# A change to a kernel

A Trainium2 kernel in raw Bass. Each change is traced through the code before it is run; then its result is given, and at the end why.

## The inputs

From the reference program:

~~~python
kernel_name = 'mk_perceiver_d2_seqx_r8_c82c2b'
~~~

The reference program's inputs, by name, type and shape:

~~~text
x: float32 [128, 32, 128]
ctx_768: float32 [128, 257, 96]
L0_xattn_Wq: float32 [128, 1024]
L0_xattn_Wk: float32 [96, 1024]
L0_xattn_Wv: float32 [96, 1024]
L0_xattn_Wo: float32 [1024, 128]
L0_xattn_bo: float32 [128]
L0_attn_Wq: float32 [128, 16, 64]
L0_attn_Wk: float32 [128, 16, 64]
L0_attn_Wv: float32 [128, 16, 64]
L0_attn_Wo: float32 [16, 64, 128]
L0_attn_proj: float32 [64, 64]
L0_attn_W1: float32 [128, 512]
L0_attn_b1: float32 [512]
L0_attn_W2: float32 [512, 128]
L0_attn_b2: float32 [128]
L0_attn_ln1_g: float32 [128]
L0_attn_ln1_b: float32 [128]
L0_attn_ln2_g: float32 [128]
L0_attn_ln2_b: float32 [128]
L0_ffn_gate_w: float32 [8, 128]
L0_ffn_w1: float32 [8, 128, 128]
L0_ffn_b1: float32 [8, 128]
L0_ffn_w2: float32 [8, 128, 128]
L0_ffn_b2: float32 [8, 128]
L0_ffn_w3: float32 [8, 128, 128]
L0_ffn_b3: float32 [8, 128]
L0_ffn_sw1: float32 [256, 128]
L0_ffn_sw2: float32 [256, 128]
L0_ffn_sw3: float32 [128, 256]
L1_xattn_q_w: float32 [128, 128]
L1_xattn_q_b: float32 [128]
L1_xattn_kv_w: float32 [96, 256]
L1_xattn_kv_b: float32 [256]
L1_xattn_proj_w: float32 [128, 128]
L1_xattn_proj_b: float32 [128]
L1_attn_Wq: float32 [128, 128]
L1_attn_Wk: float32 [128, 128]
L1_attn_Wv: float32 [128, 128]
L1_attn_Wo: float32 [128, 128]
L1_attn_bo: float32 [128]
L1_ffn_gate_w: float32 [32, 128]
L1_ffn_expert_gate: float32 [32, 64, 128]
L1_ffn_expert_up: float32 [32, 64, 128]
L1_ffn_expert_down: float32 [32, 128, 64]
L1_ffn_shared_gate_w: float32 [64, 128]
L1_ffn_shared_up_w: float32 [64, 128]
L1_ffn_shared_down_w: float32 [128, 64]
~~~

## The kernel

This version passes the check below. Parts that the changes do not touch are left out, as marked.

~~~python
from contextlib import ExitStack
import numpy as np
import concourse.bass as bass
from concourse import mybir
F32 = mybir.dt.float32
F32R = mybir.dt.float32r
ACT = mybir.ActivationFunctionType
ALU = mybir.AluOpType
AX = mybir.AxisListType
B, N, D = 128, 32, 128
P = 128
T = B * N // P
SEQ = P // N
C, CA = 96, 97
NK = 257
H = 16
HG = 4
DH0 = 64
DH1 = D // H
EPS_LN = 1e-5
# ... lines 21 to 25 left out
def at(ap, t):
    return ap[:, bass.ds(t, 1), :].rearrange("p t n -> p (t n)")
class Chain:
    def __init__(self, eng, sem, per_tile):
        self.eng, self.sem, self.per, self.base, self.n = eng, sem, per_tile, 0, 0
    def tile(self, t):
        self.base, self.n = t * self.per, 0
    def done(self, ins):
        self.n += 1
        ins.then_inc(self.sem, 1)
        self.eng.wait_ge(self.sem, self.base + self.n)
    def end(self):
        assert self.n == self.per, (self.n, self.per)
# ... lines 39 to 41 left out
        sb = lambda n, s: ctx.enter_context(nc.sbuf_tensor(n, s, F32))
        self.x = sb("x", [P, T, D])
        self.stats = sb("stats", [P, T, 6])
        self.mean = sb("mean", [P, T])
# ... lines 46 to 48 left out
        self.rstd = sb("rstd", [P, T])
        self.ident = sb("ident", [P, P])
        self.sems = []
        self.ps = ctx.enter_context(nc.psum_tensor("ps", [P, 8, 512], F32))
    def sem(self, name):
        self.sems.append(self.nc.alloc_semaphore(name))
        return self.sems[-1]
# ... lines 56 to 59 left out
def add_to_x_and_count(nc, k, chain, t, psum, bias, xs=None):
    xt = at(k.x, t)
    chain.done(nc.vector.tensor_tensor(xt, psum, xt, ALU.add))
    chain.done(nc.vector.tensor_tensor(xt, xt, bias, ALU.add))
    nc.vector.nop(nofuse=True)
    return nc.vector.bn_stats(at(k.stats, t), xt)
def rstd_dve(nc, k, dve, ln, eps):
    col = lambda n: k.stats[:, :, n:n + 1].rearrange("p t o -> p (t o)")
    h = k.half
    nc.vector.tensor_tensor(h[:, 0, :], col(1), col(4), ALU.add)
    nc.vector.tensor_tensor(h[:, 1, :], col(1), col(4), ALU.subtract)
    nc.vector.tensor_tensor(h[:, 2, :], col(2), col(5), ALU.add).then_inc(ln, 1)
    dve.wait_ge(ln, 1)
    nc.vector.tensor_scalar(k.mean[:, :], h[:, 0, :], 0.5, None, ALU.mult)
    nc.vector.tensor_tensor(h[:, 3, :], h[:, 1, :], h[:, 1, :], ALU.mult)
    nc.vector.tensor_scalar(h[:, 4, :], h[:, 2, :], 1.0 / D, eps, ALU.mult, ALU.add).then_inc(ln, 1)
    dve.wait_ge(ln, 2)
    nc.vector.scalar_tensor_tensor(k.var_eps[:, :], h[:, 3, :], 0.25, h[:, 4, :], ALU.mult, ALU.add).then_inc(ln, 1)
    dve.wait_ge(ln, 4)
    nc.vector.reciprocal(k.rstd[:, :], k.std[:, :]).then_inc(ln, 1)
    dve.wait_ge(ln, 5)
# ... lines 81 to 83 left out
def normalise(nc, k, out, t):
    return nc.vector.tensor_scalar(out, at(k.x, t), k.mean[:, bass.ds(t, 1)], k.rstd[:, bass.ds(t, 1)],
                                   ALU.subtract, ALU.mult)
def split(nc, dve, hi, lo, src, count, n):
    nc.vector.tensor_copy(hi, src).then_inc(count, 1)
    dve.wait_ge(count, n + 1)
    return nc.vector.tensor_tensor(lo, src, hi.bitcast(F32), ALU.subtract)
# ... lines 91 to 94 left out
def stage_xattn(nc, k, name, w, ctx_t, ctx_k, ctx_l, last_mask, scratch, next_loads,
                x_dram=None, ident=None):
    first = name == "l0"
    with ExitStack() as ctx:
        sb = lambda n, s: ctx.enter_context(nc.sbuf_tensor(f"{name}_{n}", s, F32))
        sem = lambda n: k.sem(f"{name}_{n}")
# ... lines 101 to 103 left out
        bo = sb("bo", [P, D])
        W = sb("W", [B, H, D])
        w_in = sem("w_in")
        ps = k.ps
        with ExitStack() as prep:
            psb = lambda n, s: prep.enter_context(nc.sbuf_tensor(f"{name}_{n}", s, F32))
            psem = lambda n: k.sem(f"{name}_{n}")
            made = psem("made")
            moved = psem("moved")
# ... lines 113 to 122 left out
                hm, qb = psb("hm", [P, H]), psb("qb", [P, 1])
# ... lines 124 to 222 left out
        xn = sb("xn", [P, D])
        xnT = sb("xnT", [P, P])
# ... lines 225 to 227 left out
        den = sb("den", [P, 2, HG])
        rden = sb("rden", [P, 2, HG])
        pT = sb("pT", [P, 2, HG * P])
# ... lines 231 to 236 left out
        S_B, T_B, A_B, O_B = 0, 4, 6, 7
        ln, xn_ok, xt_mm, xt_sb = sem("ln"), sem("xn_ok"), sem("xt_mm"), sem("xt_sb")
        q_mm, q_sb, s_mm, nm_ok = sem("q_mm"), sem("q_sb"), sem("s_mm"), sem("nm_ok")
        exp_ok, norm_ok, t_mm = sem("exp_ok"), sem("norm_ok"), sem("t_mm")
        pt_a, pt_v, o_mm, o_sb = sem("pt_a"), sem("pt_v"), sem("o_mm"), sem("o_sb")
        out_mm, x_ok, steps, last_ok = sem("out_mm"), sem("x_ok"), sem("steps"), sem("last_ok")
# ... lines 243 to 246 left out
        def tiles(eng, tile):
            tile(0, 0, 1, first=True)
            with eng.Fori(0, (T - 4) // 2) as i:
                tile(2 * i + 1, 1, i + 2)
                tile(2 * i + 2, 0, i + 2)
            tile(T - 3, 1, T // 2)
            tile(T - 2, 0, T // 2, x_after=False)
            tile(T - 1, 1, None, x_after=False, last=True)
# ... lines 255 to 280 left out
        def _(pe):
# ... lines 282 to 289 left out
            def scores(b, j, after):
                for hg in range(HG):
                    if after is not None:
                        pe.wait_ge(exp_ok, 4 * after + hg + 1)
                    last_i = nc.tensor.matmul(ps[:, S_B + hg, 0:NK], q1[:, j, hg, b, :],
                                              ctxT[:, j, b * NK:b * NK + NK], start=True, stop=True)
                    if hg % 2:
                        last_i.then_inc(s_mm, 1)
# ... lines 298 to 361 left out
        def _(dve):
# ... lines 363 to 374 left out
            def divide(u, b):
                par = b % 2
                dve.wait_ge(exp_ok, 4 * u + 4)
                chain.done(nc.vector.reciprocal(rden[:, par, :], den[:, par, :]))
                nc.vector.tensor_tensor(last_p[:, HG * b:HG * b + HG], probs[:, par, :, NK - 1], rden[:, par, :],
                                        ALU.mult)
                for hg in range(HG):
                    pr = probs[:, par, hg, 0:NK - 1]
                    last_i = nc.vector.tensor_scalar(pr, pr, rden[:, par, hg:hg + 1], None, ALU.mult)
                last_i.then_inc(norm_ok, 1)
            def residual(t):
                dve.wait_ge(out_mm, t + 1)
                add_to_x_and_count(nc, k, chain, t, ps[:, A_B, 0:D], bo[:, :]).then_inc(x_ok, 1)
# ... lines 388 to 427 left out
        def _(act):
# ... lines 429 to 431 left out
            def exps(u, par):
                for hg in range(HG):
                    if hg % 2 == 0:
                        act.wait_ge(nm_ok, 2 * u + hg // 2 + 1)
                    nc.scalar.activation(probs[:, par, hg, :], ps[:, S_B + hg, 0:NK], ACT.Exp,
                                         bias=nmax[:, par, hg:hg + 1], accum_out=den[:, par, hg:hg + 1]
                                         ).then_inc(exp_ok, 1)
            def tile(t, j, fills, first=False, x_after=True, last=False):
                for b in range(SEQ):
                    u = 4 * t + b
                    if b < SEQ - 1 or not last:
                        exps(u + 1, (b + 1) % 2)
                    act.wait_ge(t_mm, u + 1)
                    nc.scalar.copy(pT[:, 0, :], ps[:, T_B, :]).then_inc(pt_a, 1)
                    act.wait_ge(o_mm, u + 1)
                    nc.scalar.copy(oT[:, j, :, b, :], ps[0:CA, O_B, :].rearrange("c (h n) -> c h n", h=H)
                                   ).then_inc(o_sb, 1)
                    if b == SEQ - 2 and x_after:
                        turned(t + 2)
# ... lines 451 to 459 left out
def performer_weights(nc, ctx, w):
    sizes = {"wqT": [P, H // 2, D], "wkT": [P, H // 2, D], "projT": [P, DH0], "wq": [P, H * DH0], "wk": [P, H * DH0],
# ... lines 462 to 466 left out
    bufs = {n: ctx.enter_context(nc.sbuf_tensor(f"enc_{n}", size, F32)) for n, size in sizes.items()}
    return bufs, [(bufs[n], w[n]) for n in sizes]
def stage_performer(nc, k, bufs):
    HALF = 8 * DH0
    dn = float(DH0) ** -0.25
    with ExitStack() as ctx:
        sb = lambda n, s: ctx.enter_context(nc.sbuf_tensor(f"enc_{n}", s, F32))
        ps = k.ps
# ... lines 475 to 478 left out
        with ExitStack() as att:
            sb = lambda n, s: att.enter_context(nc.sbuf_tensor(f"enc_{n}", s, F32))
            sem = lambda n: k.sem(f"enc_{n}")
            wq, wk, wv, wo, blocks, mask = [bufs[n] for n in ("wq", "wk", "wv", "wo", "blocks", "mask")]
# ... lines 483 to 486 left out
            with ExitStack() as prep:
                psb = lambda n, s: prep.enter_context(nc.sbuf_tensor(f"enc_{n}", s, F32))
# ... lines 489 to 495 left out
                made, moved, ln = psem("made"), psem("moved"), psem("ln_a")
                xn_ok, xt_mm, xt_sb = psem("xn_ok_a"), psem("xt_mm_a"), psem("xt_sb_a")
                d_mm, max_ok, steps, fin = psem("d_mm"), psem("max_ok"), psem("steps_a"), psem("fin")
                block = prep.enter_context(nc.Block())
                @block.tensor
                def _(pe):
# ... lines 502 to 509 left out
                    def turn(g, j):
                        pe.wait_ge(xn_ok, g + 1)
                        for n in range(4):
                            last = nc.tensor.transpose(ps[:, 4 + j, n * P:n * P + P], xn4[:, j, n, :], k.ident[:, :])
                        last.then_inc(xt_mm, 1)
# ... lines 515 to 539 left out
                def _(dve):
# ... lines 541 to 545 left out
                    def normal(g, j):
                        for n in range(4):
                            last = normalise(nc, k, xn4[:, j, n, :], 4 * g + n)
                        last.then_inc(xn_ok, 1)
# ... lines 550 to 587 left out
            xn, xr = sb("xn", [P, D]), sb("xr", [P, D])
            xnT = sb("xnT", [P, P])
# ... lines 590 to 594 left out
            va = sb("va", [P, H, DH0 + 1])
            sm = sb("sm", [P, 4, 512])
            at_sb, atT = sb("at", [P, 1024]), sb("atT", [P, 1024])
            diag, mx, cc = sb("diag", [P, H]), sb("mx", [P, H]), sb("cc", [P, H])
# ... lines 599 to 685 left out
            def _(pe):
# ... lines 687 to 690 left out
                def step(t, front=True, x_after=True):
# ... lines 692 to 710 left out
            def _(act):
# ... lines 712 to 730 left out
                def step(t, fr=True, x_after=True):
                    act.wait_ge(qt_mm, t + 1)
                    nc.scalar.activation(qfT[:, :], both(RA), ACT.Copy, bias=EPS_KERN).then_inc(qt_ok, 1)
                    if fr:
                        for part in range(4):
                            front(t + 1, part)
                    act.wait_ge(at_mm, t + 1)
                    nc.scalar.copy(atT[:, :], both(RB)).then_inc(atT_ok, 1)
                    if fr:
                        front(t + 1, 4)
                    if x_after:
                        x_next(t + 2)
# ... lines 743 to 751 left out
            def _(dve):
# ... lines 753 to 774 left out
                def divide(t, half):
                    dve.wait_ge(o_mm, 2 * t + half + 1)
                    pair = (RB, RA)[half]
                    for par in range(2):
                        src = ps[:, pair + par, 0:260].rearrange("p (n e) -> p n e", e=65)
# ... lines 780 to 782 left out
                    for par in range(2):
                        src = ps[:, pair + par, 0:260].rearrange("p (n e) -> p n e", e=65)
# ... lines 785 to 789 left out
                def residual(t):
                    normalise(nc, k, xr[:, :], t).then_inc(xr_ok, 1)
                    dve.wait_ge(xr_ok, t + 1)
                    dve.wait_ge(wo_mm, t + 1)
                    nc.vector.tensor_tensor(at(res, t), ps[:, RA, 0:D], xr[:, :], ALU.add).then_inc(res_ok, 1)
                    dve.wait_ge(res_ok, t + 2)
                    nc.vector.nop(nofuse=True)
                    nc.vector.bn_stats(at(k.stats, t), at(res, t))
# ... lines 798 to 800 left out
                def step(t, fr=True, x_after=True):
                    if fr:
                        parts(t + 1)
                    mask_s(t, 0)
                    mask_s(t, 1)
                    if fr:
                        front_q(t + 1)
                    if x_after:
                        dve.wait_ge(xt_mm, t + 2)
                        x_norm(t + 2)
                    divide(t, 0)
                    divide(t, 1)
                    residual(t)
# ... lines 814 to 830 left out
        with ExitStack() as net:
# ... lines 832 to 840 left out
            ln, n1, n2, o1_ok = sem("ln"), sem("n1"), sem("n2"), sem("o1_ok")
# ... lines 842 to 845 left out
            def _(pe):
                def turn(t, j):
                    pe.wait_ge(stage_ok, t + 1)
                    nc.tensor.transpose(ps[:, 0, 0:P], staged[:, j, :], k.ident[:, :]).then_inc(tr_mm, 1)
# ... lines 850 to 876 left out
            def _(dve):
# ... lines 878 to 894 left out
                def count(t):
                    dve.wait_ge(y_ok, t + 1)
                    nc.vector.nop(nofuse=True)
                    nc.vector.bn_stats(at(k.stats, t), at(res, t))
# ... lines 899 to 915 left out
            def _(act):
                rstd_act(nc, k, act, ln)
                def turn(t):
                    act.wait_ge(tr_mm, t + 1)
                    nc.scalar.copy(o1T[:, :], ps[:, 0, 0:P]).then_inc(tr_ok, 1)
                def expo(t, j):
                    act.wait_ge(z_ok, t + 1)
                    nc.scalar.activation(ez[:, :], z[:, j, :], ACT.Exp).then_inc(e_ok, 1)
# ... lines 924 to 961 left out
        with ExitStack() as end:
            sem = lambda n: k.sem(f"fin_{n}")
            centred = end.enter_context(nc.sbuf_tensor("fin_centred", [P, 2, D], F32))
            ln, sub, st = sem("ln"), sem("sub"), sem("st")
# ... lines 966 to 970 left out
            def _(dve):
# ... lines 972 to 975 left out
                def add(t, j):
# ... lines 977 to 979 left out
                def count(t):
                    dve.wait_ge(st, t + 1)
                    nc.vector.nop(nofuse=True)
                    nc.vector.bn_stats(at(k.stats, t), at(k.x, t))
# ... lines 984 to 994 left out
def ranked_mask(nc, dve, count, s, gt, eq, lower, mask, n, keep, base):
    shape = [P, T, n, n]
# ... lines 997 to 1008 left out
def router_logits(nc, k, ctx, name, gate, gate_in, n_experts, logits, sb, sem):
    xn, xnT = sb("xn_r", [P, 2, D]), sb("xnT_r", [P, 2, P])
    xn_ok, xt_mm, xt_sb, lg_mm = sem("xn_ok_r"), sem("xt_mm_r"), sem("xt_sb_r"), sem("lg_mm")
    ps = k.ps
# ... lines 1013 to 1035 left out
def stage_moe0(nc, k, w):
    ED = E0 * D
    with ExitStack() as ctx:
        sb = lambda n, s: ctx.enter_context(nc.sbuf_tensor(f"m0_{n}", s, F32))
        ps = k.ps
# ... lines 1041 to 1047 left out
        with ExitStack() as r:
            rsb = lambda n, s: r.enter_context(nc.sbuf_tensor(f"m0_{n}", s, F32))
            rsem = lambda n: k.sem(f"m0_{n}")
            gate, lower = rsb("gate", [P, E0]), rsb("lower", [P, E0, E0])
            lg, mx = rsb("lg", [P, T, E0]), rsb("mx", [P, T])
            gt, eq = rsb("gt", [P, T, E0, E0]), rsb("eq", [P, T, E0, E0])
            g_in, w_in, ln, st, ex = rsem("g_in"), rsem("w_in"), rsem("ln"), rsem("st"), rsem("ex")
# ... lines 1055 to 1097 left out
        with ExitStack() as m:
            sb = lambda n, s: m.enter_context(nc.sbuf_tensor(f"m0_{n}", s, F32))
            sem = lambda n: k.sem(f"m0_{n}")
            xn, xnT = sb("xn", [P, D]), sb("xnT", [P, P])
# ... lines 1102 to 1107 left out
            H1, X3, HT, UP, XT = 0, 2, 4, 6, 7
# ... lines 1109 to 1113 left out
            def _(pe):
                def turn(t):
                    pe.wait_ge(xn_ok, t + 1)
                    nc.tensor.transpose(ps[:, XT, 0:P], xn[:, :], k.ident[:, :]).then_inc(xt_mm, 1)
# ... lines 1118 to 1127 left out
                def step(t, nxt=True):
                    pe.wait_ge(x_ok, t + 1)
# ... lines 1130 to 1137 left out
                    if nxt:
                        pe.wait_ge(xt_sb, t + 2)
# ... lines 1140 to 1156 left out
                pe.wait_ge(xt_sb, 1)
# ... lines 1158 to 1164 left out
            def _(act):
                def turn(t):
                    act.wait_ge(xt_mm, t + 1)
                    nc.scalar.copy(xnT[:, :], ps[:, XT, 0:P]).then_inc(xt_sb, 1)
# ... lines 1169 to 1173 left out
                def step(t, nxt=True):
                    if nxt:
                        turn(t + 1)
                    act.wait_ge(ht_mm, t + 1)
                    nc.scalar.copy(hT[:, :], both(HT)).then_inc(ht_ok, 1)
                    if nxt:
                        silus(t + 1)
                turn(0)
                silus(0)
                with act.Fori(0, T - 1) as t:
                    step(t)
                step(T - 1, nxt=False)
            @block.vector
            def _(dve):
                dve.sem_inc(x_ok, 1)
                dve.sem_inc(y2_ok, 1)
                chain = Chain(dve, steps, 2)
                def weigh(t):
                    dve.wait_ge(h1_mm, t + 1)
                    nc.vector.tensor_tensor(ex(z[:, :]), ex(both(H1)), col(score, t), ALU.mult).then_inc(z_raw, 1)
                    dve.wait_ge(sa_ok, t + 1)
                    nc.vector.tensor_tensor(sh[:, :], ps[:, UP, 2 * P:4 * P], sa[:, :], ALU.mult).then_inc(sh_ok, 1)
                def step(t, nxt=True, nxt2=True):
                    chain.tile(t)
                    xt = at(k.x, t)
                    dve.wait_ge(zo_mm, t + 1)
                    nc.vector.tensor_tensor(xt, ps[:, XT, P:P + D], xt, ALU.add).then_inc(x_ok, 1)
                    dve.wait_ge(x3_mm, t + 1)
                    nc.vector.tensor_tensor(ex(g3[:, :]), ex(both(X3)), col(gain, t), ALU.mult).then_inc(g3_raw, 1)
                    if nxt:
                        weigh(t + 1)
                    if nxt2:
                        dve.wait_ge(xt_mm, t + 2)
                        normalise(nc, k, xn[:, :], t + 2).then_inc(xn_ok, 1)
                    dve.wait_ge(x2_mm, t + 1)
                    nc.vector.tensor_tensor(x2[:, :], both(HT), b2[:, :], ALU.add).then_inc(y2_ok, 1)
                    dve.wait_ge(y2_ok, t + 2)
                    dve.wait_ge(g3_ok, t + 1)
                    chain.done(nc.vector.tensor_tensor(x2[:, :], x2[:, :], g3[:, :], ALU.mult))
                    nc.vector.tensor_reduce(y[:, :], x2[:, :].rearrange("p (e d) -> p d e", e=E0), AX.X,
                                            ALU.add).then_inc(x2_ok, 1)
                    dve.wait_ge(x2_ok, t + 1)
                    chain.done(nc.vector.tensor_tensor(xt, xt, y[:, :], ALU.add))
                    nc.vector.nop(nofuse=True)
                    nc.vector.bn_stats(at(k.stats, t), xt)
                    chain.end()
                normalise(nc, k, xn[:, :], 0).then_inc(xn_ok, 1)
                weigh(0)
                dve.wait_ge(xt_mm, 1)
                normalise(nc, k, xn[:, :], 1).then_inc(xn_ok, 1)
                with dve.Fori(0, T - 2) as t:
                    step(t)
                step(T - 2, nxt2=False)
                step(T - 1, nxt=False, nxt2=False)
            @block.gpsimd
            def _(pool):
                def bias1(t):
                    pool.wait_ge(z_raw, t + 1)
                    nc.gpsimd.tensor_tensor(z[:, :], z[:, :], b1[:, :], ALU.add).then_inc(z_ok, 1)
                def step(t, nxt=True):
                    nc.gpsimd.tensor_tensor(ex(mb3[:, :]), ex(b3[:, :]), col(mask, t), ALU.mult).then_inc(mb3_ok, 1)
                    pool.wait_ge(mb3_ok, t + 1)
                    pool.wait_ge(g3_raw, t + 1)
                    nc.gpsimd.tensor_tensor(g3[:, :], g3[:, :], mb3[:, :], ALU.add).then_inc(g3_ok, 1)
                    pool.wait_ge(g3_ok, t + 1)
                    if nxt:
                        bias1(t + 1)
                bias1(0)
                with pool.Fori(0, T - 1) as t:
# ... lines 1243 to 1250 stand in the diff
    with ExitStack() as ctx:
# ... lines 1252 to 1448 stand in the diff
    NU = len(UNITS)
    COLS = (E1 + 1) * I1
    NPAIR = E1 // 2
    with ExitStack() as ctx:
        sb = lambda n, s: ctx.enter_context(nc.sbuf_tensor(f"m1_{n}", s, F32))
        ps = k.ps
        comb = sb("comb", [P, T, E1 + 1])
        wg, wu, wd = sb("wg", [P, COLS]), sb("wu", [P, COLS]), sb("wd", [P, NPAIR + 1, D])
        wide = ctx.enter_context(nc.sbuf_tensor("m1_wide", [P, 4, E1 * I1], F32R))
        loads = [(wg, w["wg"]), (wu, w["wu"]), (wd, w["wd"])]
        with ExitStack() as r:
            rsb = lambda n, s: r.enter_context(nc.sbuf_tensor(f"m1_{n}", s, F32))
# ... lines 1461 to 1468 left out
            g_in, w_in, ln, st, sg = rsem("g_in"), rsem("w_in"), rsem("ln"), rsem("st"), rsem("sg")
# ... lines 1470 to 1473 left out
            def _(sp):
                sp.dma_start(gate[:, :], w["gate"]).then_inc(g_in, 16)
                sp.dma_start(lower[:, :, :], w["lower"]).then_inc(g_in, 16)
                for dst, src in loads:
                    sp.dma_start(dst[:], src).then_inc(w_in, 16)
# ... lines 1479 to 1485 left out
            def _(act):
                rstd_act(nc, k, act, ln)
# ... lines 1488 to 1491 left out
            def _(dve):
                rstd_dve(nc, k, dve, ln, EPS_LN)
                vector(dve)
                dve.wait_ge(w_in, 16 * len(loads))
                for n, src in enumerate((wg, wu)):
                    split(nc, dve, wide[:, 2 * n, :], wide[:, 2 * n + 1, :], src[:, 0:E1 * I1], halves, n)
# ... lines 1498 to 1500 left out
                nc.vector.tensor_reduce(gs[:, :, :], four, AX.X, ALU.add).then_inc(st, 1)
                dve.wait_ge(st, 1)
                ranked_mask(nc, dve, st, gs, gt[:, :, :, :], eq[:, :, :, :], lower, gm[:, :, :], 8, 4, 1)
                nc.vector.tensor_tensor(four, four, gm[:, :, :, None].to_broadcast([P, T, 8, 4]), ALU.mult).then_inc(st, 1)
# ... lines 1505 to 1514 left out
                nc.vector.scalar_tensor_tensor(rest[:, :, :], rest[:, :, :], 0.0, sc[:, :, :], ALU.is_lt,
                                               ALU.mult).then_inc(st, 1)
                dve.wait_ge(st, 10)
                nc.vector.tensor_reduce(tot[:, :], rest[:, :, :], AX.X, ALU.add).then_inc(st, 1)
# ... lines 1519 to 1521 left out
                nc.vector.reciprocal(tot[:, :], tot[:, :]).then_inc(st, 1)
# ... lines 1523 to 1525 left out
        with ExitStack() as m:
            sb = lambda n, s: m.enter_context(nc.sbuf_tensor(f"m1_{n}", s, F32))
            sem = lambda n: k.sem(f"m1_{n}")
            xn, xnT = sb("xn", [P, D]), sb("xnT", [P, 2, P])
# ... lines 1530 to 1533 left out
            (xn_ok, xt_mm, xt_sb, gu_mm, sg_ok, hh_raw, hh_ok, tr_mm, tr_ok, dn_mm, out_mm, x_ok, steps) = [sem(n) for n in (
                "xn_ok xt_mm xt_sb gu_mm sg_ok hh_raw hh_ok tr_mm tr_ok dn_mm out_mm x_ok steps").split()]
            G_B, T_B, ACC, XT = 0, 4, 6, 7
            block = m.enter_context(nc.Block())
            @block.tensor
            def _(pe):
                def turn(t):
                    pe.wait_ge(xn_ok, t + 1)
                    nc.tensor.transpose(ps[:, XT, 0:P], xn[:, :], k.ident[:, :]).then_inc(xt_mm, 1)
# ... lines 1543 to 1599 left out
            def _(act):
                def turn(t, j):
                    act.wait_ge(xt_mm, t + 1)
                    nc.scalar.copy(xnT[:, j, :], ps[:, XT, 0:P]).then_inc(xt_sb, 1)
# ... lines 1604 to 1607 left out
                def moved(g, j, v):
                    par = (NU * j + g) % 2
                    p, n = (P, 512) if UNITS[g] > 1 else (I1, P)
                    act.wait_ge(tr_mm, v + 1)
                    nc.scalar.copy(hT[0:p, par, 0:n], ps[0:p, T_B + par, 0:n]).then_inc(tr_ok, 1)
                def tile(t, j, last=False):
                    for g in range(NU):
                        v = NU * t + g
                        if g < NU - 1:
                            silu(g + 1, j, v + 1)
                        elif not last:
                            silu(0, 1 - j, v + 1)
                        if g == 1 and not last:
                            turn(t + 1, 1 - j)
                        moved(g, j, v)
# ... lines 1623 to 1630 left out
            def _(dve):
                def weights(t, j):
                    nc.vector.tensor_scalar(comb_t[:, j, :], at(comb, t), 1.0, None, ALU.mult)
                def up(g, j, v):
                    par, n = (NU * j + g) % 2, UNITS[g] * I1
                    dve.wait_ge(sg_ok, v + 1)
                    nc.vector.tensor_tensor(hh[:, par, 0:n], ps[:, G_B + 2 * par + 1, 0:n], sg[:, par, 0:n],
                                            ALU.mult).then_inc(hh_raw, 1)
                def parts(t, j):
                    dve.wait_ge(xt_sb, t + 1)
                    split(nc, dve, xh[:, j, :], xl[:, j, :], xnT[:, j, :], xh_ok, t).then_inc(xs_ok, 1)
                def out(t):
                    dve.wait_ge(dn_mm, NU * t + NU)
                    nc.vector.tensor_tensor(at(k.x, t), ps[:, ACC, 0:D], at(k.x, t), ALU.add).then_inc(x_ok, 1)
                def tile(t, j, first=False, last=False, last2=False):
                    for g in range(NU):
# ... lines 1647 to 1657 left out
                        if g == 2 and not last and not last2:
                            dve.wait_ge(xt_mm, t + 2)
                            normalise(nc, k, xn[:, :], t + 2).then_inc(xn_ok, 1)
                normalise(nc, k, xn[:, :], 0).then_inc(xn_ok, 1)
# ... lines 1662 to 1664 left out
                dve.wait_ge(xt_mm, 1)
                normalise(nc, k, xn[:, :], 1).then_inc(xn_ok, 1)
# ... lines 1667 to 1675 left out
            def _(pool):
                def weigh(g, j, v):
# ... lines 1678 to 1680 left out
                    nc.gpsimd.tensor_tensor(h, h, comb_t[:, j, EG * g:EG * g + n, None].to_broadcast([P, n, I1]),
                                            ALU.mult).then_inc(hh_ok, 1)
# ... lines 1683 to 1694 left out
def program(nc, d, out, scratch):
    with ExitStack() as ctx:
        k = Core(nc, ctx)
        with ExitStack() as layer0:
            enc, enc_loads = performer_weights(nc, layer0, {n[2:]: a for n, a in d.items() if n.startswith("e_")})
            stage_xattn(nc, k, "l0", {n[3:]: a for n, a in d.items() if n.startswith("a0_")},
                        d["ctx_t"], d["ctx_k"], d["ctx_l"], d["last_mask"], scratch, enc_loads, d["x"], d["ident"])
# ... lines 1702 to 1711 left out
def layout(v):
    f = np.float32
    rows = lambda a, n=P: np.broadcast_to(np.asarray(a), (n, np.asarray(a).shape[-1]))
    x = np.asarray(v["x"]).reshape(B * N, D)
    c = np.asarray(v["ctx_768"])
    ca = np.concatenate([c, np.ones((B, NK, 1), f)], axis=2).reshape(T, SEQ, NK, CA)
# ... lines 1718 to 1720 left out
    last_mask = np.tile(np.repeat(np.eye(2 * SEQ, SEQ, dtype=f), HG, axis=0), (HG, 1))
    pad = lambda a: np.concatenate([a, np.zeros((a.shape[0], 1), f)], axis=1)
    two = lambda a: a.reshape(H // 2, P, a.shape[1]).transpose(1, 0, 2)
    d = {"x": x, "ident": np.eye(P, dtype=f), "ctx_t": ctx_t, "ctx_k": ctx_k, "ctx_l": ctx_l,
# ... lines 1725 to 1730 left out
    kv = np.concatenate([np.asarray(v["L1_xattn_kv_w"]), np.asarray(v["L1_xattn_kv_b"])[None]], axis=0).T
# ... lines 1732 to 1734 left out
    d["a1_head_mask"] = np.repeat(np.eye(H, dtype=f), DH1, axis=0)
# ... lines 1736 to 1738 left out
    same = lambda n, size: np.repeat(np.repeat(np.eye(n, dtype=f), size, 0), size, 1)
# ... lines 1740 to 1744 left out
    d["e_mask"] = same(SEQ, N)
# ... lines 1746 to 1748 left out
    d["e_rows"] = np.stack([rows(v[n]) for n in ("L0_attn_ln1_g", "L0_attn_ln1_b", "L0_attn_b2", "L0_attn_ln2_g",
                                                 "L0_attn_ln2_b")], axis=1)
# ... lines 1751 to 1755 left out
        d["m_" + n] = rows(np.asarray(v["L0_ffn_" + n]).reshape(-1))
    d["m_gate"], d["m_lower"] = np.asarray(v["L0_ffn_gate_w"]).T, lower
    d["m_sw12"] = np.concatenate([np.asarray(v["L0_ffn_sw1"]), np.asarray(v["L0_ffn_sw2"])]).T
    d["m_sw3"] = np.asarray(v["L0_ffn_sw3"]).T.reshape(2, P, D).transpose(1, 0, 2)
    for n in "qkvo":
        d["s_w" + n] = np.asarray(v["L1_attn_W" + n]).T
    d["s_bo"] = rows(v["L1_attn_bo"])
    start = 2.0 ** (-2.0 ** (-(np.log2(H) - 3)))
# ... lines 1764 to 1770 stand in the diff
    d["g_wu"] = both("L1_ffn_expert_up", "L1_ffn_shared_up_w")
    wd = np.zeros(((E1 + 2) * I1, D), f)
    wd[:E1 * I1] = np.asarray(v["L1_ffn_expert_down"]).transpose(0, 2, 1).reshape(E1 * I1, D)
    wd[E1 * I1:(E1 + 1) * I1] = np.asarray(v["L1_ffn_shared_down_w"]).T
    d["g_wd"] = wd.reshape(E1 // 2 + 1, P, D).transpose(1, 0, 2)
    return {n: np.ascontiguousarray(a) for n, a in d.items()}
def kernel(**inputs):
    import concourse.bacc as bacc
# ... lines 1779 to 1781 left out
    aps = {n: nc.dram_tensor(f"in_{n}", a.shape, mybir.dt.from_np(a.dtype), kind="ExternalInput").ap()
           for n, a in arrays.items()}
    out = nc.dram_tensor("out_x", (B * N, D), F32, kind="ExternalOutput").ap()
# ... lines 1785 to 1787 left out
    return r.results[0]["out_x"].reshape(B, N, D)
~~~

## The check

Each version is built for the chip and then run in the instruction-level simulator with its race detector on. The run must end, and the outputs must be finite and agree with the reference within bounds. A version can fail by a data race, a semaphore race, a deadlock, NaN or inf, wrong values, a read of memory that it has not written, or a refusal by the build. The simulator fills memory that was never written with NaN and refuses most reads of bytes that still belong to an earlier tile.

## Change 1, to the kernel above

~~~diff
--- before.py
+++ after.py
@@ -1243,8 +1243,7 @@
                     step(t)
                 step(T - 1, nxt=False)
 def alibi_weights(nc, ctx, w):
-    sizes = [(n, [P, D]) for n in ("wq", "wk", "wv", "wo", "bo")] + [
-        ("alibi", [P, H, N]), ("hm", [P, H]), ("bm", [P, SEQ])]
+    sizes = [(n, [P, D]) for n in ("wq", "wk", "wv", "wo", "bo")] + [("alibi", [P, H, N]), ("hm4", [P, HG])]
     bufs = [ctx.enter_context(nc.sbuf_tensor(f"al_{n}", size, F32)) for n, size in sizes]
     return bufs, [(b, w[n]) for b, (n, size) in zip(bufs, sizes)]
 def stage_alibi(nc, k, bufs):
@@ -1252,197 +1251,190 @@
         sb = lambda n, s: ctx.enter_context(nc.sbuf_tensor(f"al_{n}", s, F32))
         sem = lambda n: k.sem(f"al_{n}")
         ps = k.ps
-        wq, wk, wv, wo, bo, alibi, hm, bm = bufs
-        xn, xnT = sb("xn", [P, D]), sb("xnT", [P, P])
-        qT = sb("qT", [P, P])
-        vbd = sb("vbd", [P, 2, H * (D + DH1)])
-        kbd = sb("kbd", [P, SEQ, H, N])
-        e, pT = sb("e", [P, H, N]), sb("pT", [P, H, N])
-        pbd = sb("pbd", [P, 2, H, SEQ, N])
-        mx, den, rec = sb("mx", [P, H]), sb("den", [P, H]), sb("rec", [P, H])
+        wq, wk, wv, wo, bo, alibi, hm4 = bufs
+        DA = DH1 + 1
+        wqs = sb("wqs", [P, D])
+        shift = sb("shift", [P, T])
+        xn, xnT = sb("xn", [P, D]), sb("xnT", [P, 2, P])
+        kq = sb("kq", [P, 2, P])
+        kbd = sb("kbd", [P, SEQ, HG, N])
+        va = sb("va", [P, 2, H, DA])
+        e, pT = sb("e", [P, H, N]), sb("pT", [P, 2, H, N])
+        mx, rec = sb("mx", [P, H]), sb("rec", [P, H])
+        o = sb("o", [P, H, DH1])
         aT = sb("aT", [P, P])
-        zero_ok = sem("zero_ok")
-        (ln, xn_ok, xt_mm, xt_sb, kq_mm, v_mm, k_ok, q_ok, v_ok, s_mm, sub_ok, exp_ok, pt_ok, pbd_ok, o_mm, at_ok,
-         wo_mm, x_ok, steps, steps_x) = [sem(n) for n in (
-             "ln xn_ok xt_mm xt_sb kq_mm v_mm k_ok q_ok v_ok s_mm sub_ok exp_ok pt_ok pbd_ok o_mm at_ok "
-             "wo_mm x_ok steps steps_x").split()]
-        XT, K_B, Q_B, S_B, O_B, WO, V_B = range(7)
+        (ln, set_ok, xn_ok, xt_mm, xt_sb, kq_mm, kq_ok, v_mm, v_ok, kbd_ok, bo_ok, s_mm, mx_ok, sub_ok, exp_ok, pt_ok,
+         o_mm, rec_ok, o_ok, at_mm, at_ok, wo_mm, x_ok) = [sem(n) for n in (
+             "ln set_ok xn_ok xt_mm xt_sb kq_mm kq_ok v_mm v_ok kbd_ok bo_ok s_mm mx_ok sub_ok exp_ok pt_ok "
+             "o_mm rec_ok o_ok at_mm at_ok wo_mm x_ok").split()]
+        S_B, KQ_B, V_B, O_B, X_B = 0, 4, 5, 6, 7
+        A_AT, W_AT = P, 2 * P
+        by_head = lambda ap: ap.rearrange("p (g f) n -> p g f n", g=HG)
+        s_all = ps[:, S_B:S_B + HG, 0:HG * N].rearrange("p g (f n) -> p g f n", f=HG)
         block = ctx.enter_context(nc.Block())
-        def tiles(eng, step):
-            step(0, 0, first=True)
-            with eng.Fori(0, (T - 4) // 2) as i:
-                for j in (1, 0):
-                    step(2 * i + 2 - j, j)
-            step(T - 3, 1, nxt3=False)
-            step(T - 2, 0, nxt2=False, nxt3=False)
-            step(T - 1, 1, nxt=False, nxt2=False, nxt3=False)
+        def steps(step):
+            everything = lambda d: True
+            def within(t):
+                return lambda d: 0 <= t + d < T
+            for t in range(-3, 2):
+                step(t, t % 2, within(t))
+            return everything, within
+        def run(eng, step):
+            everything, within = steps(step)
+            with eng.Fori(0, (T - 6) // 2) as i:
+                step(2 * i + 2, 0, everything)
+                step(2 * i + 3, 1, everything)
+            for t in range(T - 4, T + 1):
+                step(t, t % 2, within(t))
         @block.tensor
         def _(pe):
-            def turn(t):
-                pe.wait_ge(xn_ok, t + 1)
-                nc.tensor.transpose(ps[:, XT, 0:P], xn[:, :], k.ident[:, :]).then_inc(xt_mm, 1)
-            def keys_queries(t):
+            def scores(t):
+                pe.wait_ge(sub_ok, t + 1)
+                pe.nop(nofuse=True)
+                for hg in range(HG):
+                    r = N * hg
+                    for b in range(SEQ):
+                        nc.tensor.matmul(ps[N * b:N * b + N, S_B + hg, 0:HG * N], k.ident[r:r + N, r:r + N],
+                                         alibi[r:r + N, HG * hg:HG * hg + HG, :], start=True, stop=False)
+                pe.wait_ge(kbd_ok, t + 1)
+                pe.nop(nofuse=True)
+                for hg in range(HG):
+                    r = N * hg
+                    for b in range(SEQ):
+                        last = nc.tensor.matmul(ps[N * b:N * b + N, S_B + hg, 0:HG * N], kq[r:r + N, 1, N * b:N * b + N],
+                                                kbd[r:r + N, b, :, :], start=False, stop=True)
+                last.then_inc(s_mm, 1)
+            def keys_queries(t, j):
                 pe.wait_ge(xt_sb, t + 1)
-                nc.tensor.matmul(ps[:, K_B, 0:P], wk[:, :], xnT[:, :], start=True, stop=True)
-                nc.tensor.matmul(ps[:, Q_B, 0:P], wq[:, :], xnT[:, :], start=True, stop=True).then_inc(kq_mm, 1)
-            def value(t):
-                nc.tensor.matmul(ps[:, V_B, 0:P], xnT[:, :], wv[:, :], start=True, stop=True).then_inc(v_mm, 1)
-            def scores(t):
-                pe.wait_ge(q_ok, t + 1)
-                pe.wait_ge(k_ok, t + 1)
-                for b in range(SEQ):
-                    last = nc.tensor.matmul(ps[N * b:N * b + N, S_B, :], qT[:, N * b:N * b + N],
-                                            kbd[:, b, :, :], start=True, stop=True)
-                last.then_inc(s_mm, 1)
+                nc.tensor.matmul(ps[:, KQ_B, 0:P], wk[:, :], xnT[:, j, :], start=True, stop=True)
+                nc.tensor.matmul(ps[:, KQ_B, P:2 * P], wqs[:, :], xnT[:, j, :], start=True, stop=True).then_inc(kq_mm, 1)
+            def value(t, j):
+                pe.wait_ge(v_ok, t + 1)
+                nc.tensor.matmul(ps[:, V_B, 0:P], xnT[:, j, :], wv[:, :], start=True, stop=True).then_inc(v_mm, 1)
             def values(t, j):
-                pe.wait_ge(pbd_ok, t + 2)
-                pe.wait_ge(v_ok, t + 1)
-                blocks = vbd[:, j, 0:H * D].rearrange("p (h c) -> p h c", h=H)
+                pe.wait_ge(pt_ok, t + 1)
+                pe.wait_ge(v_ok, t + 2)
+                pe.nop(nofuse=True)
                 for h in range(H):
-                    last = nc.tensor.matmul(ps[:, O_B, 0:P], blocks[:, h, :],
-                                            pbd[:, j, h, :, :].rearrange("p b n -> p (b n)"),
-                                            start=h == 0, stop=h == H - 1)
+                    for b in range(SEQ):
+                        r = N * b
+                        last = nc.tensor.matmul(ps[r:r + N, O_B, DA * h:DA * h + DA], pT[r:r + N, j, h, :],
+                                                va[r:r + N, j, h, :], start=True, stop=True)
                 last.then_inc(o_mm, 1)
-            def out(t):
-                pe.wait_ge(at_ok, t + 1)
-                pe.wait_ge(x_ok, t + 1)
-                nc.tensor.matmul(ps[:, WO, 0:D], aT[:, :], wo[:, :], start=True, stop=True).then_inc(wo_mm, 1)
-            def step(t, j, first=False, nxt=True, nxt2=True, nxt3=True):
-                if nxt:
-                    pe.wait_ge(sub_ok, 2 * t + 2)
+            def step(t, j, has):
+                if has(1):
                     scores(t + 1)
-                if nxt2:
-                    keys_queries(t + 2)
-                if not first:
-                    out(t - 1)
-                values(t, j)
-                if nxt2:
-                    pe.wait_ge(v_ok, t + 2)
-                    value(t + 2)
-                if nxt3:
-                    turn(t + 3)
-            pe.sem_inc(o_mm, 2)
-            turn(0)
-            keys_queries(0)
-            value(0)
-            turn(1)
-            scores(0)
-            keys_queries(1)
-            pe.wait_ge(v_ok, 1)
-            value(1)
-            turn(2)
-            tiles(pe, step)
-            out(T - 1)
+                if has(-1):
+                    pe.wait_ge(o_ok, t)
+                    pe.wait_ge(x_ok, t)
+                    nc.tensor.transpose(ps[:, X_B, A_AT:A_AT + P], o[:, :, :].rearrange("p h d -> p (h d)"),
+                                        k.ident[:, :]).then_inc(at_mm, 1)
+                if has(3):
+                    pe.wait_ge(xn_ok, t + 4)
+                    nc.tensor.transpose(ps[:, X_B, 0:P], xn[:, :], k.ident[:, :]).then_inc(xt_mm, 1)
+                if has(2):
+                    keys_queries(t + 2, j)
+                    value(t + 2, j)
+                if has(-1):
+                    pe.wait_ge(at_ok, t)
+                    if has(3):
+                        pe.wait_ge(xt_sb, t + 4)
+                    nc.tensor.matmul(ps[:, X_B, W_AT:W_AT + D], aT[:, :], wo[:, :], start=True, stop=True).then_inc(wo_mm, 1)
+                if has(0):
+                    values(t, j)
+            pe.wait_ge(set_ok, 3)
+            run(pe, step)
         @block.scalar
         def _(act):
+            def normal(t):
+                nc.scalar.activation(xn[:, :], at(k.x, t), ACT.Identity, bias=shift[:, bass.ds(t, 1)],
+                                     scale=k.rstd[:, bass.ds(t, 1)]).then_inc(xn_ok, 1)
+            def step(t, j, has):
+                if has(3):
+                    act.wait_ge(xt_mm, t + 4)
+                if has(-1):
+                    act.wait_ge(at_mm, t)
+                    nc.scalar.copy(aT[:, :], ps[:, X_B, A_AT:A_AT + P]).then_inc(at_ok, 1)
+                if has(3):
+                    nc.scalar.copy(xnT[:, 1 - j, :], ps[:, X_B, 0:P]).then_inc(xt_sb, 1)
+                if has(1):
+                    act.wait_ge(v_mm, t + 2)
+                    nc.scalar.copy(va[:, 1 - j, :, 0:DH1],
+                                   ps[:, V_B, 0:P].rearrange("p (h d) -> p h d", h=H)).then_inc(v_ok, 1)
+                if has(2):
+                    act.wait_ge(kq_mm, t + 3)
+                    nc.scalar.copy(kq[:, :, :], ps[:, KQ_B, 0:2 * P].rearrange("p (a q) -> p a q", a=2)).then_inc(kq_ok, 1)
+                if has(1):
+                    act.wait_ge(sub_ok, t + 3)
+                    nc.scalar.activation(e[:, :, :], e[:, :, :], ACT.Exp).then_inc(exp_ok, 1)
+                if has(4):
+                    normal(t + 4)
+            act.sem_inc(v_ok, 1)
             rstd_act(nc, k, act, ln)
-            def turn(t):
-                act.wait_ge(xt_mm, t + 1)
-                nc.scalar.copy(xnT[:, :], ps[:, XT, 0:P]).then_inc(xt_sb, 1)
-            def query(t):
-                act.wait_ge(kq_mm, t + 1)
-                nc.scalar.mul(qT[:, :], ps[:, Q_B, 0:P], DH1 ** -0.5).then_inc(q_ok, 1)
-            def value(t, j):
-                act.wait_ge(v_mm, t + 1)
-                nc.scalar.copy(vbd[:, j, :].rearrange("p (h c) -> p h c", h=H)[:, :, 0:DH1],
-                               ps[:, V_B, 0:P].rearrange("p (h d) -> p h d", h=H)).then_inc(v_ok, 1)
-            def expo(t):
-                act.wait_ge(sub_ok, 2 * t + 2)
-                nc.scalar.activation(e[:, :, :], e[:, :, :], ACT.Exp).then_inc(exp_ok, 1)
-            def moved(t):
-                act.wait_ge(o_mm, t + 3)
-                nc.scalar.copy(aT[:, :], ps[:, O_B, 0:P]).then_inc(at_ok, 1)
-            def step(t, j, first=False, nxt=True, nxt2=True, nxt3=True):
-                if nxt2:
-                    query(t + 2)
-                if not first:
-                    moved(t - 1)
-                if nxt:
-                    expo(t + 1)
-                if nxt2:
-                    value(t + 2, j)
-                if nxt3:
-                    turn(t + 3)
-            turn(0)
-            query(0)
-            act.wait_ge(zero_ok, 1)
-            value(0, 0)
-            turn(1)
-            query(1)
-            expo(0)
-            value(1, 1)
-            turn(2)
-            tiles(act, step)
-            moved(T - 1)
+            act.wait_ge(set_ok, 3)
+            normal(0)
+            run(act, step)
         @block.vector
         def _(dve):
+            nc.vector.memset(va[:, :, :, DH1:DA], 1.0).then_inc(set_ok, 1)
+            nc.vector.tensor_scalar(wqs[:, :], wq[:, :], DH1 ** -0.5, None, ALU.mult).then_inc(set_ok, 1)
+            rstd_dve(nc, k, dve, ln, EPS_LN)
+            nc.vector.scalar_tensor_tensor(shift[:, :], k.mean[:, :], -1.0, k.rstd[:, :], ALU.mult,
+                                           ALU.mult).then_inc(set_ok, 1)
+            def exponents(t):
+                dve.wait_ge(s_mm, t + 1)
+                nc.vector.tensor_reduce(by_head(mx[:, :, None])[:, :, :, 0], s_all, AX.X, ALU.max).then_inc(mx_ok, 1)
+                dve.wait_ge(mx_ok, t + 1)
+                dve.wait_ge(pt_ok, t)
+                nc.vector.tensor_tensor(by_head(e[:, :, :]), s_all,
+                                        by_head(mx[:, :, None]).to_broadcast([P, HG, HG, N]),
+                                        ALU.subtract).then_inc(sub_ok, 1)
+            def residual(t):
+                dve.wait_ge(bo_ok, t + 1)
+                dve.wait_ge(wo_mm, t + 1)
+                xt = at(k.x, t)
+                nc.vector.tensor_tensor(xt, ps[:, X_B, W_AT:W_AT + D], xt, ALU.add).then_inc(x_ok, 1)
+            def turn(t, j):
+                dve.wait_ge(exp_ok, t + 1)
+                nc.vector.transpose(pT[:, j, :, :].rearrange("p h n -> p (h n)"),
+                                    e[:, :, :].rearrange("p h n -> p (h n)")).then_inc(pt_ok, 1)
+            def count(t):
+                dve.wait_ge(x_ok, t + 2)
+                nc.vector.nop(nofuse=True)
+                nc.vector.bn_stats(at(k.stats, t), at(k.x, t))
+            def divide(t):
+                dve.wait_ge(o_mm, t + 1)
+                src = ps[:, O_B, 0:H * DA].rearrange("p (h d) -> p h d", h=H)
+                nc.vector.reciprocal(rec[:, :, None], src[:, :, DH1:DA]).then_inc(rec_ok, 1)
+                dve.wait_ge(rec_ok, t + 1)
+                nc.vector.tensor_tensor(o[:, :, :], src[:, :, 0:DH1], rec[:, :, None].to_broadcast([P, H, DH1]),
+                                        ALU.mult).then_inc(o_ok, 1)
+            def step(t, j, has):
+                if has(1):
+                    exponents(t + 1)
+                if has(-1):
+                    residual(t - 1)
+                if has(1):
+                    turn(t + 1, 1 - j)
+                if has(-1):
+                    count(t - 1)
+                if has(0):
+                    divide(t)
+            dve.sem_inc(sub_ok, 1)
             dve.sem_inc(x_ok, 1)
-            nc.vector.memset(vbd[:, :, :], 0.0).then_inc(zero_ok, 1)
-            rstd_dve(nc, k, dve, ln, EPS_LN)
-            soft, outs = Chain(dve, steps, 4), Chain(dve, steps_x, 2)
-            hk = [P, H, N]
-            def keys(t):
-                dve.wait_ge(kq_mm, t + 1)
-                shape = [P, SEQ, H, N]
-                nc.vector.tensor_tensor(kbd[:, :, :, :], ps[:, K_B, 0:P].rearrange("p (b n) -> p b n", b=SEQ)[
-                    :, :, None, :].to_broadcast(shape), hm[:, None, :, None].to_broadcast(shape), ALU.mult).then_inc(k_ok, 1)
-            def exponents(t):
-                soft.tile(t)
-                dve.wait_ge(s_mm, t + 1)
-                nc.vector.tensor_tensor(e[:, :, :], ps[:, S_B, :].rearrange("p (h n) -> p h n", h=H), alibi[:, :, :],
-                                        ALU.add).then_inc(sub_ok, 1)
-                dve.wait_ge(sub_ok, 2 * t + 1)
-                soft.done(nc.vector.tensor_reduce(mx[:, :], e[:, :, :], AX.X, ALU.max))
-                nc.vector.tensor_tensor(e[:, :, :], e[:, :, :], mx[:, :, None].to_broadcast(hk),
-                                        ALU.subtract).then_inc(sub_ok, 1)
-            def spread(t, j):
-                dve.wait_ge(exp_ok, t + 1)
-                soft.done(nc.vector.tensor_reduce(den[:, :], e[:, :, :], AX.X, ALU.add))
-                soft.done(nc.vector.reciprocal(rec[:, :], den[:, :]))
-                soft.done(nc.vector.tensor_tensor(e[:, :, :], e[:, :, :], rec[:, :, None].to_broadcast(hk), ALU.mult))
-                dve.wait_ge(pbd_ok, t + 1)
-                nc.vector.transpose(pT[:, :, :].rearrange("p h n -> p (h n)"),
-                                    e[:, :, :].rearrange("p h n -> p (h n)")).then_inc(pt_ok, 1)
-                soft.end()
-            def residual(t):
-                outs.tile(t)
-                dve.wait_ge(wo_mm, t + 1)
-                add_to_x_and_count(nc, k, outs, t, ps[:, WO, 0:D], bo[:, :]).then_inc(x_ok, 1)
-            def step(t, j, first=False, nxt=True, nxt2=True, nxt3=True):
-                if nxt:
-                    dve.wait_ge(pt_ok, t + 1)
-                    exponents(t + 1)
-                if nxt2:
-                    keys(t + 2)
-                if nxt3:
-                    dve.wait_ge(xt_mm, t + 3)
-                    normalise(nc, k, xn[:, :], t + 3).then_inc(xn_ok, 1)
-                if nxt:
-                    spread(t + 1, 1 - j)
-                if not first:
-                    residual(t - 1)
-            normalise(nc, k, xn[:, :], 0).then_inc(xn_ok, 1)
-            dve.wait_ge(xt_mm, 1)
-            normalise(nc, k, xn[:, :], 1).then_inc(xn_ok, 1)
-            keys(0)
-            dve.wait_ge(xt_mm, 2)
-            normalise(nc, k, xn[:, :], 2).then_inc(xn_ok, 1)
-            exponents(0)
-            keys(1)
-            spread(0, 0)
-            tiles(dve, step)
-            residual(T - 1)
+            run(dve, step)
         @block.gpsimd
         def _(pool):
-            pool.sem_inc(pbd_ok, 1)
-            shape = [P, H, SEQ, N]
-            with pool.Fori(0, T // 2) as i:
-                for j in range(2):
-                    t = 2 * i + j
-                    pool.wait_ge(pt_ok, t + 1)
-                    pool.wait_ge(o_mm, t + 1)
-                    nc.gpsimd.tensor_tensor(pbd[:, j, :, :, :], pT[:, :, None, :].to_broadcast(shape),
-                                            bm[:, None, :, None].to_broadcast(shape), ALU.mult).then_inc(pbd_ok, 1)
+            def step(t, j, has):
+                if has(2):
+                    pool.wait_ge(kq_ok, t + 3)
+                    shape = [P, SEQ, HG, N]
+                    nc.gpsimd.tensor_tensor(kbd[:, :, :, :], kq[:, 0, :].rearrange("p (b n) -> p b n", b=SEQ)[
+                        :, :, None, :].to_broadcast(shape), hm4[:, None, :, None].to_broadcast(shape),
+                        ALU.mult).then_inc(kbd_ok, 1)
+                    xt = at(k.x, t + 2)
+                    nc.gpsimd.tensor_tensor(xt, xt, bo[:, :], ALU.add).then_inc(bo_ok, 1)
+            run(pool, step)
 def stage_moe1(nc, k, w):
     EG = 8
     UNITS = [8, 8, 8, 8, 1]
@@ -1764,7 +1756,7 @@
     slopes = np.array([start * start ** i for i in range(H)], f)
     rel = np.abs(np.arange(N)[None, :] - np.arange(N)[:, None]).astype(f)
     d["s_alibi"] = np.tile(-slopes[None, :, None] * rel[:, None, :], (SEQ, 1, 1))
-    d["s_hm"], d["s_bm"] = d["a1_head_mask"], np.repeat(np.eye(SEQ, dtype=f), N, axis=0)
+    d["s_hm4"] = np.tile(np.repeat(np.eye(HG, dtype=f), DH1, axis=0), (HG, 1))
     both = lambda e, sh: np.concatenate([np.asarray(v[e]).reshape(E1 * I1, D), np.asarray(v[sh])]).T
     d["g_gate"], d["g_lower"] = np.asarray(v["L1_ffn_gate_w"]).T, lower
     d["g_wg"] = both("L1_ffn_expert_gate", "L1_ffn_shared_gate_w")
~~~

### Trace

1. Inventory.
- `alibi_weights`: `hm` and `bm` go, `hm4` [P,4] comes; seven loads replace eight.
- Buffers: new `wqs`, `shift`, `kq`, `va`, `o`; `xnT` and `pT` doubled; `kbd` shrinks to [P,4,4,32]; `vbd`, `pbd`, `qT`, `den` go.
- Semaphores: 23 names replace 21. Banks: S 0-3, KQ 4, V 5, O 6, X 7 (columns 0, 128 and 256).
- Schedule: `steps`/`run`, t from -3 to 32.
- PE: scores by row tile with alibi accumulated in PSUM, KQ pair, value, values with a ones column, two transposes and the Wo product in bank 7.
- Act: normalise, four copies, exp. DVE: max, subtract, transpose, divide, residual, count. Pool: `kbd` and the `bo` add.
- `layout`: `s_hm4` replaces `s_hm`/`s_bm`.

2. Loop cover. T = 32. Python steps are -3..1, `Fori(0, 13)` gives 2..27, then 28..32. In the loop every `has` is true; the largest index is 27+4 = 31. At 28, `has(4)` is false. At 32 only `has(-1)` holds, tile 31. -3 % 2 = 1, so parity agrees throughout.

3. Layout and arithmetic. `hm4` is 32 rows (four heads by 8 dims) tiled four times, so partition 32hg+8f+d selects f. `kbd[r:r+N,b]` against `kq[r:r+N,1,...]` gives [query, (f, key)] for head 4hg+f. `wqs` holds the scale. `alibi` is tiled every 32 partitions, and an identity block puts row n at query n, once for each b. The 32x32 transpose gives `pT[32b+key, h, query]`; with `va` [key, 9] the ninth column is the sum. The arithmetic matches the old softmax.

4. Start. `set_ok` reaches 3 through memset, `wqs` and `shift`, all DVE. PE and Act wait for 3, which also covers `k.rstd`. `shift` = -mean*rstd suits Identity with scale and bias. The ones column is written before PE reads it.

5. First trips. Step -3: `normal(0)` gives xn_ok 1, transpose gives xt_mm 1, copy gives xt_sb 1, `normal(1)` gives xn_ok 2. Step -2: KQ(0) waits xt_sb 1, `value(0)` waits v_ok 1 (the `sem_inc`), Act copies `kq`, Pool makes kbd_ok 1 and bo_ok 1. Step -1: `scores(0)` waits sub_ok 1 (the `sem_inc`) and kbd_ok 1; `va(0)` brings v_ok to 2, so `value(1)` passes. DVE then does `exponents(0)` (pt_ok 0) and `turn(0,0)`. Progress holds.

6. Steady trip, t = 10. PE: `scores(11)` sub_ok 12, kbd_ok 12; transpose o(9) o_ok 10, x_ok 10; xn transpose xn_ok 14; KQ(12) xt_sb 13; `value(12)` v_ok 13; Wo at_ok 10, xt_sb 14; `values(10)` pt_ok 11, v_ok 12. Act waits xt_mm 14 before both copies, then v_mm 12, kq_mm 13, sub_ok 13. DVE waits s_mm 12, pt_ok 11, wo_mm 10, exp_ok 12, o_mm 11. Each producer is earlier in the same step or in the step before, so no cycle appears.

7. Bank 7 is shared by PE, Act and DVE. Can PE write while another reads? The o transpose waits x_ok t, which is residual(t-2). Wo waits both Act copies. DVE reads after wo_mm. The next o transpose waits x_ok again. Odd case at t = 1: the o(0) transpose comes before the xn_ok 5 wait, while Act's `xnT` copy of tile 3 belongs to step 0. o_ok 1 follows `turn(1)`, which waits exp_ok 2, issued on Act after that copy; ScalarE is FIFO. Ordered.

8. Bank 4: KQ(t+2) over Act's `kq` copy of tile t+1. xt_sb t+3 comes before that copy and does not cover it. In the same PE step `scores(t+1)` waited kbd_ok t+2, which follows kq_ok t+2. That closes it, also at t = 29 where no xn transpose runs.

9. Single `kq` and `kbd`. Act writes `kq` tile t+2 after kq_mm t+3, after `scores(t+1)` on PE, which completes in order. Pool's earlier `kq` read was waited by those scores. Pool rewrites `kbd` after kq_ok t+3. Ordered.

10. `va` half 1-j at step t overwrites tile t-1. v_mm t+2 precedes `values(t-1)` and would not suffice. Act has also waited at_mm t, after o_ok t, after o_mm t. At t = 29 and 30 the at_mm wait remains. Closed.

11. `pT` half for t+1 overwrites t-1: `divide(t-1)` waited o_mm t. `e`: pt_ok, sub_ok and exp_ok form the chain. `xnT` half: xt_mm t+4 follows KQ(t+1) and value(t+1). `xn`: rewritten after xt_mm. `o`: divide(t) waits o_mm t+1, issued behind the o transpose. Bank 6: values(t) follows o_ok t. Banks 0-3: sub_ok t+2.

12. `k.x`: Pool adds `bo` to tile t+2 after kq_ok t+3, well after `normal(t+2)`, so the norm sees x without bias. `residual` waits bo_ok. `count(t)` waits x_ok t+2, which includes tile t because of the initial 1.

13. PSUM groups. In scores, bank hg is used only by row tile hg; each quadrant gets one start=True, then one start=False over the same 128 columns, with no other start there between. Bits remain set. KQ's second start clears bits only, after a finished product.

14. `values` uses row tiles 0, 32, 64, 96 in bank 6. Do they collide? Row tile b writes only partitions 32b..32b+31, so each bank × quadrant has one row tile. The Trainium skill's PSUM page measures the collision between row tiles within one bank × quadrant; it also quotes a stricter vendor sentence about a whole bank. This remains the chief risk, with the measured rule on the kernel's side.

15. Legality. Operand starts 0/32/64/96 match row and column tiles, as the skill's TensorE page allows. Pool touches only SBUF. DVE instructions take at most one PSUM input. `s_all` spans four banks in one read, which the skill permits. All of `kq`, `va`, 144 columns of bank 6 and `mx` are written before reading. SBUF use falls. The lines that issue and count the preceding stage's loads are left out.

16. End. Step 32: o_ok 32, x_ok 32, at_mm 32, wo_mm 32, residual(31) gives x_ok 33, which `count(31)` awaits. Everything drains.

17. Weighing. No unordered access or missing increment was found. The riskiest new access is the diagonal row tiles in bank 6, closed by each writing its own quadrant at `ps[r:r + N, O_B, ...]`; the next is bank 7, closed by `pe.wait_ge(x_ok, t)` and the xt_sb/at_ok waits. The forecast is a pass, with a data-race report on PSUM as the main alternative.

Verdict before the run: it passes the check (chance of passing: 77 in 100).

### Result

The version passed the check. It also gave the right result on a Trainium2 chip.

## Why change 1 passed

A near version failed with a data race:

~~~text
RaceCondition: Single-core race (core 0)
READ(al_e) without proper synchronization with prior op WRITE(al_e) which is DVE instruction #4443, but this READ is only synchronized with DVE instructions through #4441.
Prior Instruction I-7723 : DVE TensorTensor wait:S[al_pt_ok]>=0 out=[dt.float32@al_e_set:[[512, 128], [1, 512]]] in=[dt.float32@ps_set:[[4096, 128], [512, 4], [1, 128]], dt.float32@al_mx_set:[[16, 128], [1, 16], [0, 32]]] op=AluOpType.subtract  update:S[al_sub_ok]++1
[cut]
~~~

From that version to this one:

~~~diff
--- before.py
+++ after.py
@@ -1366,5 +1366,5 @@
                     nc.scalar.copy(kq[:, :, :], ps[:, KQ_B, 0:2 * P].rearrange("p (a q) -> p a q", a=2)).then_inc(kq_ok, 1)
                 if has(1):
-                    act.wait_ge(sub_ok, t + 2)
+                    act.wait_ge(sub_ok, t + 3)
                     nc.scalar.activation(e[:, :, :], e[:, :, :], ACT.Exp).then_inc(exp_ok, 1)
                 if has(4):
~~~

The line that most easily slips is the wait before the exponential. `dve.sem_inc(sub_ok, 1)` puts one free increment in `sub_ok`, so `exponents(n)` brings it to n + 2. In step t Act exponentiates tile t+1, which `exponents(t + 1)` completes at t + 3, exactly `act.wait_ge(sub_ok, t + 3)`.

The near version waited for t + 2. At t = -1 that is 1, met by the free increment alone. The message names the DVE subtract with `S[al_pt_ok]>=0`, hence `exponents(0)`, as the unsynchronised write of `al_e`. The cut message does not name the reader; it is likely Act's `ACT.Exp`, the instruction directly behind the changed wait and the only one on Act that reads `e`. In later steps t + 2 would cover only the previous tile.

After the exponential, `dve.wait_ge(exp_ok, t + 1)` orders the transpose, and `dve.wait_ge(pt_ok, t)` orders the next overwrite of `e`. PE's smaller `pe.wait_ge(sub_ok, t + 1)` is right in `scores(t)`, because it needs only the previous tile's S banks read.

In bank 6, row tile b writes only quadrant b. The skill's PSUM page measures collisions between row tiles inside one bank × quadrant, and the chip run gave the right result.

The deciding rule, that a wait must count the free increment, comes from the code.

The trace in hindsight. The forecast was right. Step 6 decided it: at t = 10 it has Act wait for `sub_ok` 13, which is 1 plus the twelve increments of `exponents(0)` to `exponents(11)`. Step 5 had already noted the `sem_inc`, though for PE's wait. Step 11 disposes of `e` in one line, "form the chain", without saying which increment meets Act's wait; that is the place the near version broke. The recounted waits in steps 5 to 12 and 16 agree with the code. Step 15 notes that the preceding stage's load lines are left out. The result settles step 14's doubt about the diagonal row tiles in bank 6 for this kernel, on the simulator and on the chip.

To carry over. When a pipelined rewrite seeds a semaphore with `sem_inc` and different engines wait on it for different tiles, count for each wait which tile's increment meets it, starting with the first trip.
